# A change to a kernel

A Trainium2 kernel in raw Bass. Each change is traced through the code before it is run; then its result is given, and at the end why.

## The inputs

The reference program's inputs, by name, type and shape:

~~~text
x: float32 [8, 256, 512]
cond_2048: float32 [8, 512]
L0_cond_W_emb: float32 [512, 1024]
L0_cond_b_emb: float32 [1024]
L0_cond_g_norm: float32 [512]
L0_cond_W_qkv: float32 [512, 1536]
L0_cond_g_q: float32 [32]
L0_cond_g_k: float32 [32]
L0_cond_W_out: float32 [512, 512]
L1_cond_Wq: float32 [16, 256, 16]
L1_cond_Wk: float32 [16, 256, 16]
L1_cond_Wv: float32 [16, 256, 16]
L1_cond_Wo: float32 [256, 256]
~~~

## The kernel

This version passes the check below. Parts that the changes do not touch are left out, as marked.

~~~python
import concourse.bass as bass
from concourse import mybir
from contextlib import ExitStack
B, N, D, H, HD = 8, 256, 512, 16, 32
P = 128
NT = N // P
KC = D // P
G = 4
NG = H // G
NP = H // 2
S1, DK = 512, 16
ET, QT = N // P, S1 // P
SHIFT_ROW = 3 * HD
# ... lines 14 to 22 left out
MAX_T_SLOTS = {6: 1, 14: 0}
# ... lines 24 to 40 left out
def wait(eng, sem, value):
    if not isinstance(value, int) or value > 0:
        eng.wait_ge(sem, value)
def maxima_of(slot, k, batch, slots):
    heads = slots.get(slot, ())[k:k + 1] if batch is not None else ()
    return [h for h in heads if h is not None]
def settle(eng, count, batch):
    if not isinstance(batch, int):
        eng.sem_inc(count, 1)
def f32(ap):
    return ap.bitcast(F32)
def build(nc, x, cond, W_emb, b_emb, g_norm, W_qkv, g_q, g_k, W_out, L1_Wq, L1_Wk, L1_Wv, L1_Wo, out):
    ctx = ExitStack()
    with ctx:
        def sb(name, shape, dt=F32, where=ctx):
            return where.enter_context(nc.sbuf_tensor(name, shape, dt))
        def sem(name):
            return ctx.enter_context(nc.semaphore(name))
        wqkv_hi = sb("wqkv_hi", [P, KC, 3 * D], F32R)
        wqkv_lo = sb("wqkv_lo", [P, KC, 3 * D], F32R)
        wout_hi = sb("wout_hi", [P, KC, D], F32R)
        wout_lo = sb("wout_lo", [P, KC, D], F32R)
        ident_r = sb("ident_r", [P, P], F32R)
        ident = ident_r[:].bitcast(F32)
        gain_bc = sb("gain_bc", [P, HD])
        eps_col = sb("eps_col", [P, 1])
        cond_T = sb("cond_T", [P, B, KC])
        biasgain_T = sb("biasgain_T", [P, 12])
        mod_all = sb("mod_all", [P, B, 2 * KC])
        mod_cur = sb("mod_cur", [P, 2 * KC])
        wq1 = sb("wq1", [P, ET, 112])
# ... lines 72 to 86 stand in the diff
        k_stack = sb("k_stack", [SHIFT_ROW + 1, H, N], F32R)
        qk_raw = sb("qk_raw", [P, NT, 2, D])
        o_hi = sb("o_hi", [P, NG, N], F32R)
        o_lo = sb("o_lo", [P, NG, N], F32R)
        v_raw = sb("v_raw", [P, NT, D])
        e = [sb(f"e{k}", [P, NT, N]) for k in range(2)]
        head_ms = sb("head_ms", [P, 4, H])
        head_y = sb("head_y", [P, 4, H])
        head_t = sb("head_t", [P, H])
        x_in = sb("x_in", [P, NT, D])
        x_ms = sb("x_ms", [P, NT])
        x_y = sb("x_y", [P, NT])
        x_t = sb("x_t", [P, NT])
        xn_T = sb("xn_T", [P, KC, N])
        squares = [xn_T[:, 2 * k:2 * k + 2].rearrange("p c n -> p (c n)") for k in range(2)]
        xn_hi = sb("xn_hi", [P, KC, N], F32R)
        xn_lo = sb("xn_lo", [P, KC, N], F32R)
        v_pad = sb("v_pad", [P, NT, NP, PAIR])
        maxima = sb("maxima", [P, 2, NT, H // 2])
# ... lines 106 to 111 stand in the diff
        q1 = sb("q1", [96, S1], F32R)[:]
        k1 = sb("k1", [96, S1], F32R)[:]
        head1_T = sb("head1_T", [2 * DK, S1])[:]
        kv1 = sb("kv1", [112, S1])
        sums1 = kv1[0:4 * DK]
        v1 = sb("v1", [P, QT, P], F32R)
        e1 = [sb(f"e1_{k}", [P, S1]) for k in range(2)]
        min1 = sb("min1", [P, QT])
        e1_hi = sb("e1_hi", [P, QT, P], F32R)
        e1_lo = sb("e1_lo", [P, QT, P], F32R)
        def bank(name):
            return ctx.enter_context(nc.psum_tensor(name, [P, 512], F32))
        ps_logit = [bank(f"ps_logit{k}") for k in range(2)]
# ... lines 125 to 139 stand in the diff
            sem, ["p_proj1", "p_vT", "p_score1", "p_eT", "p_o1", "p_out1"])
        a_xms, a_xln, a_xy, a_xnT, a_raw, a_sq, a_ln, a_y, a_v, a_hi, a_stack, a_e, a_ohi = map(
            sem, ["a_xms", "a_xln", "a_xy", "a_xnT", "a_raw", "a_sq", "a_ln", "a_y", "a_v", "a_hi",
                  "a_stack", "a_e", "a_ohi"])
        a_oln, a_oy = map(sem, ["a_oln", "a_oy"])
        a_q1, a_vT, a_v1, a_e1, a_e1hi, a_sums = map(sem, ["a_q1", "a_vT", "a_v1", "a_e1", "a_e1hi", "a_sums"])
        v_ms, v_nt, v_y, v_qkn, v_stack, v_max, v_shift, v_oy, v_o, v_x1 = map(
            sem, ["v_ms", "v_nt", "v_y", "v_qkn", "v_stack", "v_max", "v_shift", "v_oy", "v_o",
                  "v_x1"])
        v_q1, v_k1, v_v1, v_score1, v_e1lo, v_head1, v_x2 = map(
            sem, ["v_q1", "v_k1", "v_v1", "v_score1", "v_e1lo", "v_head1", "v_x2"])
        g_mod, g_xhi, g_xlo, g_kgain, g_split, g_olo = map(
            sem, ["g_mod", "g_xhi", "g_xlo", "g_kgain", "g_split", "g_olo"])
        g_vpad, g_xn, g_x = map(sem, ["g_vpad", "g_xn", "g_x"])
        g_pad0, g_pad, g_k1hi, g_k1lo = map(sem, ["g_pad0", "g_pad", "g_k1hi", "g_k1lo"])
        passed_pool, passed_sp, passed_dve, passed_pe = map(
            sem, ["passed_pool", "passed_sp", "passed_dve", "passed_pe"])
        block = ctx.enter_context(nc.Block())
        def steps(eng, step):
# ... lines 159 to 162 left out
            with eng.Fori(2, B - 2) as i:
                step(i - 2, i - 1, i, i + 1, i + 2)
            step(B - 4, B - 3, B - 2, B - 1, None)
            step(B - 3, B - 2, B - 1, None, None)
            step(B - 2, B - 1, None, None, None)
            step(B - 1, None, None, None, None)
        @block.sync
        def _(sp):
            sp.dma_start(cond_in[:], cond).then_inc(s_cond, 16)
            sp.dma_start(rows_in[0:8, :], b_emb.rearrange("(c p) -> c p", p=P)).then_inc(s_rows, 16)
            sp.dma_start(rows_in[8:12, :], g_norm.rearrange("(c p) -> c p", p=P)).then_inc(s_rows, 16)
            w_emb_v = W_emb.rearrange("(c p) n -> p c n", p=P)
            def load_x(n):
                if not isinstance(n, int) or n > 0:
                    sp.wait_ge(p_xT, at(n, 2, 0))
                settle(sp, passed_sp, n)
# ... lines 179 to 185 stand in the diff
                sp.dma_start(gq_bc[:], g_q.partition_broadcast(P)).then_inc(s_gains, 16)
                sp.dma_start(gk_bc[:], g_k.partition_broadcast(P)).then_inc(s_gains, 16)
                sp.dma_start(w_out_in[:], W_out.rearrange("(c p) n -> p c n", p=P)).then_inc(s_wout, 16)
                for k in range(2):
                    sp.dma_start(wo1_in[k * DK:(k + 1) * DK],
                                 L1_Wo.rearrange("(j i) n -> i j n", i=DK)).then_inc(s_wo1, 16)
                for k, w in enumerate((L1_Wq, L1_Wk, L1_Wv)):
                    sp.dma_start(w1_in[:, k], w[1].rearrange("(e p) d -> p e d", p=P)).then_inc(s_w1, 16)
            def shift_rows(half, batch):
                wait(sp, v_shift, at(batch, 2, half + 1))
                settle(sp, passed_sp, batch)
                h0 = half * (H // 2)
                wait(sp, p_logit, at(batch, H, -(H // 2)) if half == 0 else at(batch, H, 0))
                settle(sp, passed_sp, batch)
                for t in range(NT):
                    sp.dma_start(
                        f32(q_stack[SHIFT_ROW:SHIFT_ROW + 1, h0:h0 + H // 2, t * P:(t + 1) * P]),
                        f32(shift_T[half][t * (H // 2):(t + 1) * (H // 2), :]),
                    ).then_inc(s_shift[half], 16)
            def step(r, l, b, f, n):
                if n is not None:
# ... lines 207 to 212 stand in the diff
                    wait(sp, v_k1, at(l, 1, 0))
                    settle(sp, passed_sp, l)
                    wait(sp, g_pad, at(l, 1, 0))
                    settle(sp, passed_sp, l)
                    sp.dma_start(mask_bc[:], cond[l].partition_broadcast(P)).then_inc(s_mask, 16)
                if r is not None:
                    sp.wait_ge(v_x2, at(r, 2, 2))
                    settle(sp, passed_sp, r)
                    sp.dma_start(out[r].rearrange("(t p) d -> p t d", p=P), x1[:]).then_inc(s_out, 16)
                if l is not None:
                    wait(sp, s_out, at(l, 16, 0))
                    settle(sp, passed_sp, l)
                    sp.dma_start(x1[:], x[l].rearrange("(t p) d -> p t d", p=P)).then_inc(s_resid, 16)
# ... lines 226 to 229 left out
            steps(sp, step)
            sp.wait_ge(s_out, 16 * B)
        @block.gpsimd
        def _(pool):
# ... lines 234 to 238 left out
            g.memset(v_pad[:], 0.0).then_inc(s_const, 1)
            pool.wait_ge(s_const, 5)
            g.affine_select(out=ident_r[:], in_=ident_zero, compare_op=ALU.not_equal, fill=1.0, base=0,
                            pattern=[[-1, P]], channel_multiplier=1).then_inc(s_ident, 1)
            for k in (2, 6):
                g.memset(v_pad[:, :, :, k * HD:(k + 1) * HD], 1.0).then_inc(s_const, 1)
            def copy(dst, src):
                return g.tensor_scalar(dst, src, 1.0, 0.0, ALU.mult, ALU.add)
            def gains():
                pool.wait_ge(s_gains, 32)
                g.tensor_tensor(gain_bc[:], gq_bc[:], gk_bc[:], ALU.mult).then_inc(s_gain, 1)
# ... lines 250 to 255 stand in the diff
                    g.tensor_tensor(block_c, block_c, ident, ALU.add).then_inc(s_wdiag, 1)
            def layer1_weights():
                pool.wait_ge(s_w1, 48)
                for k in range(3):
                    g.tensor_copy(wq1[:, :, 32 * k:32 * k + DK], w1_in[:, 0]).then_inc(s_w1sb, 1)
                    g.tensor_copy(wk1[:, :, 32 * k:32 * k + DK], w1_in[:, 1]).then_inc(s_w1sb, 1)
                g.tensor_copy(wq1[:, :, 96:96 + DK], w1_in[:, 2]).then_inc(s_w1sb, 1)
            def modulation(n):
                wait(pool, a_xnT, at(n, 4, 0))
                settle(pool, passed_pool, n)
                pool.wait_ge(s_mod, 2)
# ... lines 267 to 283 left out
            def x_split(n):
                pool.wait_ge(a_xnT, at(n, 4, 4))
                settle(pool, passed_pool, n)
                if not isinstance(n, int) or n > 0:
# ... lines 288 to 291 left out
                g.tensor_tensor(xn_lo[:], xn_T[:], f32(xn_hi[:]), ALU.subtract).then_inc(g_xlo, 1)
            def v_place(f, part):
                pool.wait_ge(a_v, at(f, 2, 2))
                settle(pool, passed_pool, f)
                wait(pool, p_o, at(f, H, -4) if part == 0 else at(f, H, 0))
                settle(pool, passed_pool, f)
                pairs = slice(0, 6) if part == 0 else slice(6, NP)
                for t in range(NT):
                    src = v_raw[:, t].rearrange("p (m k d) -> p m k d", k=2, d=HD)
                    for k in range(2):
                        ins = copy(v_pad[:, t, pairs, 4 * k * HD:(4 * k + 1) * HD], src[:, pairs, k])
                ins.then_inc(g_vpad, 1)
            def k_gain(f, t):
                pool.wait_ge(a_sq, at(f, 4, 2 * t + 2))
                k = qk_raw[:, t, 1].rearrange("p (h d) -> p h d", d=HD)
                gain = gain_bc[:].unsqueeze(1).to_broadcast([P, H, HD])
                g.tensor_tensor(k, k, gain, ALU.mult).then_inc(g_kgain, 1)
            def split(f, j):
# ... lines 310 to 314 left out
                g.tensor_tensor(dst[:, :, lo * HD:(lo + 1) * HD], val, f32(dst[:, :, 0:HD]),
                                ALU.subtract).then_inc(g_split, 1)
                copy(dst[:, :, again * HD:(again + 1) * HD], f32(dst[:, :, 0:HD])).then_inc(g_split, 1)
            def o_lo_part(b, grp):
                pool.wait_ge(a_ohi, at(b, NG, grp + 1))
                g.tensor_tensor(o_lo[:, grp], o_n[grp % 2][:], f32(o_hi[:, grp]), ALU.subtract).then_inc(g_olo, 1)
# ... lines 321 to 325 left out
                g.tensor_scalar(pad_bias[:], mask_bc[:], -1.0, 1.0, ALU.mult, ALU.add).then_inc(g_pad0, 1)
                pool.wait_ge(g_pad0, at(l, 1, 1))
                settle(pool, passed_pool, l)
                g.tensor_scalar(pad_bias[:], pad_bias[:], NEG, 0.0, ALU.mult, ALU.add).then_inc(g_pad, 1)
            def k1_split(l):
                pool.wait_ge(v_k1, at(l, 1, 1))
                settle(pool, passed_pool, l)
                copy(k1, kv1[0:96]).then_inc(g_k1hi, 1)
                pool.wait_ge(g_k1hi, at(l, 1, 1))
                g.tensor_tensor(k1[64:96], kv1[64:96], f32(k1[64:96]), ALU.subtract).then_inc(g_k1lo, 1)
                pool.wait_ge(g_k1lo, at(l, 1, 1))
# ... lines 337 to 343 stand in the diff
                for s in range(H):
                    if b is not None and s == 0:
                        v_place(b, 1)
                    if l is not None and s == 1:
                        o_lo_part(l, NG - 1)
                    if f is not None and s in (1, 3):
                        k_gain(f, s // 2)
                    if f is not None and s in HI_SLOTS:
                        split(f, HI_SLOTS[s])
                    if l is not None and s == 4:
                        mask_bias(l)
                    if l is not None and s == 9:
                        k1_split(l)
                    if b is not None and s in O_SPLIT_SLOTS:
                        o_lo_part(b, O_SPLIT_SLOTS[s])
                    if n is not None and s == 8 and not (isinstance(n, int) and n == 0):
                        x_normalise(n)
                        modulation(n)
                    if n is not None and s == 12:
# ... lines 363 to 378 stand in the diff
            def x_squares(n, t):
                act.wait_ge(s_x, at(n, 16, 16))
                wait(act, g_x, at(n, 2, 0))
                wait(act, v_ms, at(n, 4, 0))
                a.activation(xn_T[:, 2 * t:2 * t + 2].rearrange("p c n -> p (c n)"), x_in[:, t], ACT.Square,
                             scale=D ** -0.5, accum_out=x_ms[:, t:t + 1]).then_inc(a_xms, 1)
            def x_rsqrt(n):
                act.wait_ge(a_xms, at(n, 2, 2))
                wait(act, g_x, at(n, 2, 0))
                a.activation(x_y[:], x_ms[:], ACT.Ln, bias=eps_col[:]).then_inc(a_xln, 1)
                act.wait_ge(a_xln, at(n, 1, 1))
                a.activation(x_y[:], x_y[:], ACT.Exp, scale=-0.5).then_inc(a_xy, 1)
            def modulate(n, j):
                act.wait_ge(g_mod, at(n, 1, 1))
                act.wait_ge(p_xT, at(n, 2, j + 1))
                for c in (2 * j, 2 * j + 1):
                    a.activation(xn_T[:, c], ps_a[:, (c % 2) * N:(c % 2 + 1) * N], ACT.Identity,
                                 scale=mod_cur[:, c:c + 1], bias=mod_cur[:, KC + c:KC + c + 1]).then_inc(a_xnT, 1)
            def qk_out(f, j):
# ... lines 398 to 400 left out
                a.activation(qk_raw[:, t, k], ps_a[:], ACT.Copy).then_inc(a_raw, 1)
# ... lines 402 to 415 left out
            def qk_hi(f, j):
# ... lines 417 to 419 left out
                a.activation(qk_split[:, k, t, :, 0:HD], qk_raw[:, t, k].rearrange("p (h d) -> p h d", d=HD),
                             ACT.Copy).then_inc(a_hi, 1)
            def v_out(f, t):
                act.wait_ge(p_qkv, at(f, 6, 5 + t))
                wait(act, g_vpad, at(f, 2, 0))
                a.activation(v_raw[:, t], ps_a[:], ACT.Copy).then_inc(a_v, 1)
            def stack_out(f, j, ps):
                grp, k, t = j // 4, j // 2 % 2, j % 2
                dst = (q_stack, k_stack)[k]
                act.wait_ge(p_stack, at(f, 4 * NG, j + 1))
                a.activation(dst[0:SHIFT_ROW, grp * G:(grp + 1) * G, t * P:(t + 1) * P],
                             ps[0:SHIFT_ROW, :].rearrange("p (h n) -> p h n", h=G), ACT.Copy).then_inc(a_stack, 1)
            def exp(b, h):
                act.wait_ge(p_logit, at(b, H, h + 1))
                wait(act, p_o, at(b, H, h - 1))
                a.activation(e[h % 2][:].rearrange("p t n -> p (t n)"), ps_logit[h % 2][:],
                             ACT.Exp).then_inc(a_e, 1)
            def o_reciprocal(b, pair):
                grp, k = pair // 2, pair % 2
                act.wait_ge(p_o, at(b, H, 2 * pair + 2))
                wait(act, g_olo, at(b, NG, grp - 1))
                o = o_n[grp % 2][k * 2 * HD:(k + 1) * 2 * HD, :]
                a.activation(o, ps_o[2 * HD:4 * HD, 0:N], ACT.Ln).then_inc(a_oln, 1)
                act.wait_ge(a_oln, at(b, NP, pair + 1))
                a.activation(o, o, ACT.Exp, scale=-1.0).then_inc(a_oy, 1)
            def o_hi_part(b, grp):
                act.wait_ge(v_o, at(b, NP, 2 * grp + 2))
                wait(act, p_wout, at(b, 2, 0))
                a.activation(o_hi[:, grp], o_n[grp % 2][:], ACT.Copy).then_inc(a_ohi, 1)
            def q1_out(l):
                act.wait_ge(p_proj1, at(l, 2, 1))
                wait(act, p_score1, at(l, 4, 0))
                a.activation(q1, ps_c[0:96, :], ACT.Copy, scale=-(DK ** -0.5)).then_inc(a_q1, 1)
                wait(act, p_vT, at(l, 1, 0))
                a.activation(kv1[96:112], ps_c[96:112, :], ACT.Copy).then_inc(a_vT, 1)
            def v1_hi(l):
                act.wait_ge(p_vT, at(l, 1, 1))
                wait(act, p_o1, at(l, 4, 0))
                a.activation(v1[:, :, 0:DK], ps_b[:, 0:QT * DK].rearrange("p (t d) -> p t d", d=DK),
                             ACT.Copy).then_inc(a_v1, 1)
# ... lines 460 to 463 left out
            def e1_hi_out(l, q):
                act.wait_ge(p_eT, at(l, 4, q + 1))
                wait(act, p_o1, at(l, 4, q))
                a.activation(e1_hi[:].rearrange("p t n -> p (t n)"), ps_b[:], ACT.Copy).then_inc(a_e1hi, 1)
            def sums1_out(l, q):
                act.wait_ge(p_o1, at(l, 4, q + 1))
                if q == 0:
                    act.wait_ge(g_k1lo, at(l, 1, 1))
                a.activation(sums1[:, q * P:(q + 1) * P], ps_c[0:4 * DK, 0:P], ACT.Copy).then_inc(a_sums, 1)
            def step(r, l, b, f, n):
                if n is not None and isinstance(n, int) and n == 0:
# ... lines 475 to 483 stand in the diff
                    if s == 0 and l is not None:
                        o_reciprocal(l, NP - 1)
                    if b is not None and s % 2 == 0 and s >= 2:
                        o_reciprocal(b, s // 2 - 1)
                    if r is not None and s == 0:
                        sums1_out(r, 3)
                    if l is not None and s in PV1_SLOTS:
                        sums1_out(l, PV1_SLOTS[s])
                    if f is not None and QKV_SLOTS.get(s, 9) < 4:
                        qk_out(f, QKV_SLOTS[s])
                    if f is not None and 4 <= QKV_SLOTS.get(s, 9) < 6:
                        v_out(f, QKV_SLOTS[s] - 4)
                    if b is not None and s in STACK3_SLOTS:
                        stack_out(b, STACK3_SLOTS[s][0], ps_b)
# ... lines 498 to 510 left out
                    if f is not None and QKV_SLOTS.get(s, 9) < 4:
                        qk_square(f, QKV_SLOTS[s])
                    if l is not None and s == 1:
                        o_hi_part(l, NG - 1)
                    if f is not None and s in HI_SLOTS:
                        qk_hi(f, HI_SLOTS[s])
                    if b is not None and s in O_SPLIT_SLOTS:
                        o_hi_part(b, O_SPLIT_SLOTS[s])
                    if n is not None and not (isinstance(n, int) and n == 0):
                        if s in (5, 6):
                            x_squares(n, s - 5)
                        if s == 7:
# ... lines 523 to 528 stand in the diff
            v = nc.vector
            dve.wait_ge(s_condT, 1)
            v.tensor_copy(cond_T[:].rearrange("p b c -> p c b"),
                          ps_a[:, 0:KC * B].rearrange("p (c b) -> p c b", b=B)).then_inc(s_condT_sb, 1)
# ... lines 533 to 539 stand in the diff
                dve.wait_ge(s_mod_b, 1)
                v.tensor_scalar(mod_all[:, :, 0:KC], mod_all[:, :, 0:KC], 1.0, None, ALU.add).then_inc(s_mod, 1)
# ... lines 542 to 552 stand in the diff
                dve.wait_ge(s_wo1, 32)
# ... lines 554 to 561 stand in the diff
                v.scalar_tensor_tensor(out=t, in0=ms, scalar=EPS, in1=t, op0=ALU.add, op1=ALU.mult).then_inc(count, 1)
                dve.wait_ge(count, seen(2))
                v.tensor_scalar(t, t, -0.5, 1.5, ALU.mult, ALU.add).then_inc(count, 1)
                dve.wait_ge(count, seen(3))
                return v.tensor_tensor(y, y, t, ALU.mult)
            def mean_squares(f, j):
                dve.wait_ge(a_sq, at(f, 4, j + 1))
                v.tensor_reduce(head_ms[:, j], squares[j % 2].rearrange("p (h d) -> p h d", d=HD),
                                AX.X, ALU.add).then_inc(v_ms, 1)
            def qk_norm(f, j):
                t, k = j // 2, j % 2
# ... lines 573 to 579 left out
                v.tensor_tensor(val, val, head_y[:, j].unsqueeze(2).to_broadcast([P, H, HD]),
                                ALU.mult).then_inc(v_qkn, 1)
            def stack_out(f, j, ps):
                grp, k, t = j // 4, j // 2 % 2, j % 2
                dst = (q_stack, k_stack)[k]
                dve.wait_ge(p_stack, at(f, 4 * NG, j + 1))
                v.tensor_copy(dst[0:SHIFT_ROW, grp * G:(grp + 1) * G, t * P:(t + 1) * P],
                              ps[0:SHIFT_ROW, :].rearrange("p (h n) -> p h n", h=G)).then_inc(v_stack, 1)
            def row_max(b, h):
                dve.wait_ge(p_max, at(b, H, h + 1))
                v.tensor_reduce(maxima[:, h // 8, :, h % 8], ps_max[h % 2][:].rearrange("p (t n) -> p t n", t=NT),
                                AX.X, ALU.max).then_inc(v_max, 1)
            def shift_out(batch, half):
                dve.wait_ge(p_maxT, at(batch, 2, half + 1))
                wait(dve, s_shift[half], at(batch, 32, 0))
                v.tensor_scalar(shift_T[half][:], (ps_a, ps_b)[half][0:H, 0:P], -1.0, None, ALU.mult).then_inc(v_shift, 1)
            def o_norm(b, pair):
# ... lines 597 to 599 left out
                sums, dens = ps_o[0:2 * HD, 0:N], ps_o[2 * HD:4 * HD, 0:N]
# ... lines 601 to 606 left out
            def x1_out(l, t):
                dve.wait_ge(p_wout, at(l, 2, t + 1))
                dve.wait_ge(s_resid, at(l, 16, 16))
                v.tensor_tensor(x1[:, t], ps_c[:], x1[:, t], ALU.add).then_inc(v_x1, 1)
            def q1_lo(l):
                dve.wait_ge(a_q1, at(l, 1, 1))
                dve.wait_ge(a_vT, at(l, 1, 1))
                v.scalar_tensor_tensor(out=q1[32:64], in0=ps_c[32:64, :], scalar=-(DK ** -0.5),
                                       in1=f32(q1[32:64]), op0=ALU.mult, op1=ALU.subtract).then_inc(v_q1, 1)
            def k1_mask(l):
# ... lines 617 to 619 left out
                v.tensor_tensor(kv1[0:96], ps_b[0:96, :], mask_bc[0:96, :], ALU.mult).then_inc(v_k1, 1)
            def v1_lo(l):
                dve.wait_ge(a_v1, at(l, 1, 1))
                v.tensor_tensor(v1[:, :, DK:2 * DK], ps_b[:, 0:QT * DK].rearrange("p (t d) -> p t d", d=DK),
                                f32(v1[:, :, 0:DK]), ALU.subtract).then_inc(v_v1, 1)
            def score1(l, q):
# ... lines 626 to 629 left out
                v.tensor_tensor_reduce(out=e1[q % 2][:], in0=ps_c[:], in1=pad_bias[:], scale=1.0, scalar=3e38,
                                       op0=ALU.add, op1=ALU.min, accum_out=min1[:, q:q + 1]).then_inc(v_score1, 1)
            def e1_lo_out(l, q):
                dve.wait_ge(a_e1hi, at(l, 4, q + 1))
                v.tensor_tensor(e1_lo[:].rearrange("p t n -> p (t n)"), ps_b[:],
                                f32(e1_hi[:]).rearrange("p t n -> p (t n)"), ALU.subtract).then_inc(v_e1lo, 1)
            def head1_out(l, q):
                cols = slice(q * P, (q + 1) * P)
                dve.wait_ge(a_sums, at(l, 4, q + 1))
                wait(dve, p_out1, at(l, 2, 0))
                v.reciprocal(head1_T[:, cols], sums1[2 * DK:4 * DK, cols]).then_inc(v_head1, 1)
                dve.wait_ge(v_head1, at(l, 12, 3 * q + 1))
                v.tensor_tensor(head1_T[:, cols], head1_T[:, cols], sums1[0:2 * DK, cols], ALU.mult).then_inc(v_head1, 1)
                dve.wait_ge(v_head1, at(l, 12, 3 * q + 2))
                v.tensor_tensor(head1_T[:, cols], head1_T[:, cols], mask_bc[0:2 * DK, cols],
                                ALU.mult).then_inc(v_head1, 1)
            def x2_out(r, t):
                dve.wait_ge(p_out1, at(r, 2, t + 1))
                v.tensor_tensor(x1[:, t], (ps_b, ps_c)[t][:], x1[:, t], ALU.add).then_inc(v_x2, 1)
# ... lines 649 to 657 stand in the diff
                    for h in maxima_of(s, 0, f, MAX_SLOTS):
                        row_max(f, h)
                    if s == 6 and b is not None:
                        shift_out(b, 1)
                    if l is not None and s == 0:
                        o_norm(l, NP - 1)
                    if b is not None and s % 2 == 0 and s >= 2:
                        o_norm(b, s // 2 - 1)
                    if r is not None and s == 2:
                        head1_out(r, 3)
                    if f is not None and s in NORM_SLOTS:
                        qk_norm(f, NORM_SLOTS[s])
                    if f is not None and QKV_SLOTS.get(s, 9) < 4:
                        mean_squares(f, QKV_SLOTS[s])
                    if l is not None and s in WOUT_SLOTS:
                        x1_out(l, WOUT_SLOTS[s])
                    if r is not None and s == 3:
                        x2_out(r, 0)
                        x2_out(r, 1)
                    if l is not None:
                        if s == 9:
                            k1_mask(l)
                        if s == 10:
# ... lines 681 to 704 stand in the diff
            mm, tr = nc.tensor.matmul, nc.tensor.transpose
            pe.wait_ge(s_ident, 1)
            pe.wait_ge(s_cond, 16)
            pe.wait_ge(s_rows, 32)
            for c in range(KC):
                tr(ps_a[:, c * B:(c + 1) * B], cond_in[:, c * P:(c + 1) * P], ident[0:B, 0:B])
# ... lines 711 to 722 stand in the diff
                for n in range(part * half, (part + 1) * half):
# ... lines 724 to 730 stand in the diff
                freed[name] = (reader, value)
                return {"a": ps_a, "b": ps_b, "c": ps_c}[name]
            def x_T(n, j):
                ps = use("a", a_xnT, at(n, 4, 2 * j + 2))
                pe.wait_ge(g_x, at(n, 2, 2))
                for c in range(2):
                    for t in range(NT):
                        ins = tr(ps[:, c * N + t * P:c * N + (t + 1) * P],
                                 x_in[:, t, (2 * j + c) * P:(2 * j + c + 1) * P], ident)
                ins.then_inc(p_xT, 1)
            def qkv_product(f, j, part):
# ... lines 742 to 746 left out
                ins = product3(ps_a, xn_hi, xn_lo, wqkv_hi, wqkv_lo, slice(t * P, (t + 1) * P),
                               slice(k * D, (k + 1) * D), part)
                if part == 1:
                    ins.then_inc(p_qkv, 1)
            def out_product(l, t, part):
# ... lines 752 to 754 left out
                ins = product3(ps_c, o_hi, o_lo, wout_hi, wout_lo, slice(t * P, (t + 1) * P), slice(0, D), part)
                if part == 1:
                    ins.then_inc(p_wout, 1)
            def stack(f, j):
# ... lines 759 to 762 left out
                for h in range(G):
                    ins = tr(ps[0:SHIFT_ROW, h * P:(h + 1) * P].bitcast(F32R), qk_split[:, k, t, grp * G + h, :],
                             ident_r[:])
                ins.then_inc(p_stack, 1)
            def max_logits(b, h):
                wait(pe, v_max, at(b, H, h - 1))
                pe.wait_ge(a_stack, at(b, 8, 2 * (h // G + 1)))
                pe.wait_ge(v_stack, at(b, 8, 2 * (h // G + 1)))
                for t in range(NT):
                    ins = mm(ps_max[h % 2][:, t * N:(t + 1) * N], q_stack[0:SHIFT_ROW, h, t * P:(t + 1) * P],
                             k_stack[0:SHIFT_ROW, h, :], start=True, stop=True)
                ins.then_inc(p_max, 1)
            def max_T(batch, half):
                ps = use("ab"[half], v_shift, at(batch, 2, half + 1))
                pe.wait_ge(v_max, at(batch, H, (half + 1) * (H // 2)))
                tr(ps[0:H, 0:P], maxima[:, half].rearrange("p t h -> p (t h)"), ident).then_inc(p_maxT, 1)
            def logits(b, h):
                wait(pe, a_e, at(b, H, h - 1))
                pe.wait_ge(s_shift[h // 8], at(b, 32, 32))
                for t in range(NT):
                    ins = mm(ps_logit[h % 2][:, t * N:(t + 1) * N], k_stack[:, h, t * P:(t + 1) * P],
                             q_stack[:, h, :], start=True, stop=True)
                ins.then_inc(p_logit, 1)
            def weighted_v(b, h):
# ... lines 787 to 789 left out
                pe.wait_ge(a_e, at(b, H, h + 1))
                pe.wait_ge(g_vpad, at(b, 2, 1 if pair < 6 else 2))
                for t in range(NT):
                    lhsT = v_pad[:, t, pair, odd * ODD:odd * ODD + P]
                    ins = mm(ps_o[:, 0:N], lhsT, e[h % 2][:, t, :],
                             start=(odd == 0 and t == 0), stop=(odd == 1 and t == NT - 1))
                ins.then_inc(p_o, 1)
            def project1(l, k):
# ... lines 798 to 800 left out
                for t in range(ET):
                    ins = mm(ps[0:m, :], w[:, t, :], x1[:, t, :], start=(t == 0), stop=(t == ET - 1))
                ins.then_inc(p_proj1, 1)
            def v1_T(l):
# ... lines 805 to 807 left out
                for t in range(QT):
                    ins = tr(ps[:, t * DK:(t + 1) * DK], kv1[96:112, t * P:(t + 1) * P], ident[96:112, 96:112])
                ins.then_inc(p_vT, 1)
            def scores1(l, q):
# ... lines 812 to 814 left out
                mm(ps[:], q1[:, q * P:(q + 1) * P], k1, start=True, stop=True).then_inc(p_score1, 1)
            def e1_transposes(l, q):
                ps = use("b", v_e1lo, at(l, 4, q + 1))
                pe.wait_ge(a_e1, at(l, 4, q + 1))
                for t in range(QT):
                    ins = tr(ps[:, t * P:(t + 1) * P], e1[q % 2][:, t * P:(t + 1) * P], ident)
                ins.then_inc(p_eT, 1)
            def weighted_v1(l, q):
# ... lines 823 to 825 left out
                for t in range(QT):
                    mm(ps[:, 0:P], v1[:, t, :], e1_hi[:, t, :], start=(t == 0), stop=False)
                    ins = mm(ps[:, 0:P], v1[:, t, :], e1_lo[:, t, :], start=False, stop=(t == QT - 1))
                ins.then_inc(p_o1, 1)
            def out1(r, t):
                ps = use("bc"[t], v_x2, at(r, 2, t + 1))
                pe.wait_ge(v_head1, at(r, 12, 12))
                mm(ps[:], wo1[:, t * P:(t + 1) * P], head1_T, start=True, stop=True).then_inc(p_out1, 1)
            def step(r, l, b, f, n):
                if n is not None and isinstance(n, int) and n == 0:
                    modulation_product()
                if b is not None:
                    freed["a"] = (v_shift, at(b, 2, 1))
                if r is not None:
                    freed["b"] = (v_e1lo, at(r, 4, 4))
                    freed["c"] = (a_sums, at(r, 4, 3))
# ... lines 842 to 851 stand in the diff
                        if f is not None and s in QKV_SLOTS:
                            qkv_product(f, QKV_SLOTS[s], part)
                        if l is not None and s in WOUT_SLOTS:
                            out_product(l, WOUT_SLOTS[s], part)
                    def stacks(k):
                        if b is not None and s in STACK3_SLOTS:
                            stack(b, STACK3_SLOTS[s][k])
                        if f is not None and s in STACK_SLOTS:
                            stack(f, STACK_SLOTS[s][k])
                    def maxima_products(k):
# ... lines 862 to 865 left out
                    if b is not None:
                        logits(b, s)
                    if b is not None and s >= 1:
                        weighted_v(b, s - 1)
                    if l is not None and s == 0:
                        weighted_v(l, H - 1)
                    if b is not None and MAX_T_SLOTS.get(s) == 1:
                        max_T(b, 1)
                    products(0)
                    maxima_products(0)
                    if r is not None and s == 0:
# ... lines 877 to 882 stand in the diff
                    stacks(0)
                    if l is not None and s == 10:
                        v1_T(l)
                    if l is not None and s in E1T_SLOTS:
                        e1_transposes(l, E1T_SLOTS[s])
                    if r is not None and s == 3:
                        out1(r, 0)
                        out1(r, 1)
                    maxima_products(1)
                    if l is not None:
# ... lines 893 to 900 stand in the diff
_INS = ['x', 'cond_2048', 'L0_cond_W_emb', 'L0_cond_b_emb', 'L0_cond_g_norm', 'L0_cond_W_qkv', 'L0_cond_g_q',
        'L0_cond_g_k', 'L0_cond_W_out', 'L1_cond_Wq', 'L1_cond_Wk', 'L1_cond_Wv', 'L1_cond_Wo']
_OUT = ((B, N, D), 'float32')
def kernel(**inputs):
    import numpy as _np
    import concourse.bacc as _bacc
    from concourse import mybir as _mybir
    from concourse.bass_utils import run_bass_kernel_spmd as _run
    nc = _bacc.Bacc("TRN2", target_bir_lowering=False, num_devices=1)
    arrays, args = {}, []
# ... lines 911 to 919 left out
~~~

## The check

Each version is built for the chip and then run in the instruction-level simulator with its race detector on. The run must end, and the outputs must be finite and agree with the reference within bounds. A version can fail by a data race, a semaphore race, a deadlock, NaN or inf, wrong values, a read of memory that it has not written, or a refusal by the build. The simulator fills memory that was never written with NaN and refuses most reads of bytes that still belong to an earlier tile.

## Change 1, to the kernel above

~~~diff
--- before.py
+++ after.py
@@ -72,15 +72,13 @@
         wk1 = sb("wk1", [P, ET, 96])
         wo1 = sb("wo1", [2 * DK, N])[:]
         staging = ExitStack()
-        wo1_in = sb("wo1_in", [2 * DK, H, N], F32, staging)
-        w1_in = sb("w1_in", [P, 3, ET, DK], F32, staging)
         gq_bc = sb("gq_bc", [P, HD], F32, staging)
         gk_bc = sb("gk_bc", [P, HD], F32, staging)
-        w_out_in = sb("w_out_in", [P, KC, D], F32, staging)
         w_emb_in = sb("w_emb_in", [P, KC, 2 * D], F32, staging)
         w_qkv_in = sb("w_qkv_in", [P, KC, 3 * D], F32, staging)
         rows_in = sb("rows_in", [12, P], F32, staging)
         cond_in = sb("cond_in", [B, D], F32, staging)
+        mod_rows = sb("mod_rows", [B, 2 * D], F32, staging)
         staging.close()
         qk_split = sb("qk_split", [P, 2, NT, H, 3 * HD], F32R)
         q_stack = sb("q_stack", [SHIFT_ROW + 1, H, N], F32R)
@@ -106,6 +104,11 @@
         shift_T = [sb(f"shift_T{k}", [H, P], F32R) for k in range(2)]
         o_n = [sb(f"o_n{k}", [P, N]) for k in range(2)]
         ident_zero = o_n[0][:, 0:P]
+        late_staging = ExitStack()
+        wo1_in = sb("wo1_in", [2 * DK, H, N], F32, late_staging)
+        w_out_in = sb("w_out_in", [P, KC, D], F32, late_staging)
+        w1_in = sb("w1_in", [P, 3, ET, DK], F32, late_staging)
+        late_staging.close()
         x1 = sb("x1", [P, NT, D])
         mask_bc = sb("mask_bc", [P, S1])
         pad_bias = sb("pad_bias", [P, S1])
@@ -125,15 +128,17 @@
         ps_max = [bank(f"ps_max{k}") for k in range(2)]
         ps_o = bank("ps_o")
         ps_a, ps_b, ps_c = bank("ps_a"), bank("ps_b"), bank("ps_c")
-        s_cond, s_rows, s_wemb, s_wout, s_wo1, s_w1, s_gains = map(
-            sem, ["s_cond", "s_rows", "s_wemb", "s_wout", "s_wo1", "s_w1", "s_gains"])
+        s_cond, s_rows, s_wout, s_wo1, s_w1, s_gains = map(
+            sem, ["s_cond", "s_rows", "s_wout", "s_wo1", "s_w1", "s_gains"])
+        s_wemb = [sem(f"s_wemb{k}") for k in range(KC)]
         s_wqkv = [sem(f"s_wqkv{k}") for k in range(KC)]
         s_x, s_resid, s_mask, s_out = map(sem, ["s_x", "s_resid", "s_mask", "s_out"])
         s_shift = [sem(f"s_shift{k}") for k in range(2)]
         s_const, s_ident, s_condT, s_condT_sb, s_mod_ps, s_mod_b, s_mod, s_wsplit, s_w1sb, s_wo1sb, s_gain = map(
             sem, ["s_const", "s_ident", "s_condT", "s_condT_sb", "s_mod_ps", "s_mod_b", "s_mod", "s_wsplit",
                   "s_w1sb", "s_wo1sb", "s_gain"])
-        s_whi, s_ones, s_wdiag = sem("s_whi"), sem("s_ones"), sem("s_wdiag")
+        s_mod_rows, s_modT = sem("s_mod_rows"), sem("s_modT")
+        s_whi, s_ones, s_ones1, s_wdiag = sem("s_whi"), sem("s_ones"), sem("s_ones1"), sem("s_wdiag")
         p_xT, p_qkv, p_stack, p_max, p_maxT, p_logit, p_o, p_wout = map(
             sem, ["p_xT", "p_qkv", "p_stack", "p_max", "p_maxT", "p_logit", "p_o", "p_wout"])
         p_proj1, p_vT, p_score1, p_eT, p_o1, p_out1 = map(
@@ -179,7 +184,7 @@
                 sp.dma_start(x_in[:], x[n].rearrange("(t p) d -> p t d", p=P)).then_inc(s_x, 16)
             def load_weights():
                 for c in range(KC):
-                    sp.dma_start(w_emb_in[:, c], w_emb_v[:, c]).then_inc(s_wemb, 16)
+                    sp.dma_start(w_emb_in[:, c], w_emb_v[:, c]).then_inc(s_wemb[c], 16)
                 w_qkv_v = W_qkv.rearrange("(c p) n -> p c n", p=P)
                 for c in range(KC):
                     sp.dma_start(w_qkv_in[:, c], w_qkv_v[:, c]).then_inc(s_wqkv[c], 16)
@@ -207,6 +212,10 @@
                     load_x(n)
                     if isinstance(n, int) and n == 0:
                         load_weights()
+                if l is not None and isinstance(l, int) and l == 0:
+                    sp.wait_ge(s_wsplit, KC + 1)
+                    sp.wait_ge(s_wo1sb, 1)
+                    sp.wait_ge(s_w1sb, 7)
                 if l is not None:
                     wait(sp, v_head1, at(l, 12, 0))
                     settle(sp, passed_sp, l)
@@ -250,6 +259,12 @@
                 pool.wait_ge(s_gain, 1)
                 g.tensor_scalar(gain_bc[:], gain_bc[:], HD ** -0.5, 0.0, ALU.mult, ALU.add).then_inc(s_gain, 1)
                 pool.wait_ge(s_gain, 2)
+            def stack_ones():
+                pool.wait_ge(s_mod_ps, 2 * KC)
+                pool.wait_ge(s_wsplit, KC)
+                g.memset(f32(k_stack[SHIFT_ROW:SHIFT_ROW + 1, :, :]), 1.0).then_inc(s_ones, 1)
+                pool.wait_ge(s_ones, 1)
+            def out_diagonal():
                 pool.wait_ge(s_wout, 16)
                 for c in range(KC):
                     block_c = w_out_in[:, c, c * P:(c + 1) * P]
@@ -337,7 +352,7 @@
             def step(r, l, b, f, n):
                 if f is not None and isinstance(f, int) and f == 0:
                     gains()
-                    layer1_weights()
+                    stack_ones()
                 if n is not None and isinstance(n, int) and n == 0:
                     x_normalise(n)
                     modulation(n)
@@ -363,16 +378,18 @@
                         x_split(n)
                     if f is not None and s == PLACE_SLOT:
                         v_place(f, 0)
+                if f is not None and isinstance(f, int) and f == 0:
+                    out_diagonal()
+                    layer1_weights()
             steps(pool, step)
         @block.scalar
         def _(act):
             a = nc.scalar
             a.preload_act_table_set("natural_log_exp_and_others")
             act.wait_ge(s_const, 7)
-            def weights_hi():
-                for c in range(KC):
-                    act.wait_ge(s_wqkv[c], 16)
-                    a.activation(wqkv_hi[:, c], w_qkv_in[:, c], ACT.Copy).then_inc(s_whi, 1)
+            def weights_hi(c):
+                act.wait_ge(s_wqkv[c], 16)
+                a.activation(wqkv_hi[:, c], w_qkv_in[:, c], ACT.Copy).then_inc(s_whi, 1)
             def wout_hi_part():
                 act.wait_ge(s_wdiag, KC)
                 a.activation(wout_hi[:], w_out_in[:], ACT.Copy).then_inc(s_whi, 1)
@@ -475,9 +492,8 @@
                     x_squares(n, 0)
                     x_squares(n, 1)
                     x_rsqrt(n)
-                    weights_hi()
-                if f is not None and isinstance(f, int) and f == 0:
-                    wout_hi_part()
+                    weights_hi(0)
+                    weights_hi(1)
                 for s in range(H):
                     if b is not None:
                         exp(b, s)
@@ -523,6 +539,11 @@
                             x_rsqrt(n)
                     if n is not None and s in XT_SLOTS:
                         modulate(n, XT_SLOTS[s])
+                if n is not None and isinstance(n, int) and n == 0:
+                    weights_hi(2)
+                    weights_hi(3)
+                if f is not None and isinstance(f, int) and f == 0:
+                    wout_hi_part()
             steps(act, step)
         @block.vector
         def _(dve):
@@ -533,7 +554,11 @@
             v.tensor_copy(biasgain_T[:], ps_a[:, 64:76]).then_inc(s_condT_sb, 1)
             def all_modulations():
                 dve.wait_ge(s_condT_sb, 2)
-                dve.wait_ge(s_mod_ps, 1)
+                dve.wait_ge(s_mod_ps, 2 * KC)
+                for half in range(2):
+                    v.tensor_copy(mod_rows[:, half * D:(half + 1) * D],
+                                  (ps_b, ps_c)[half][0:B, :]).then_inc(s_mod_rows, 1)
+                dve.wait_ge(s_modT, 1)
                 v.tensor_tensor(mod_all[:].rearrange("p b c -> p c b"),
                                 ps_b[:, 0:2 * KC * B].rearrange("p (c b) -> p c b", b=B),
                                 biasgain_T[:, 0:8].unsqueeze(2).to_broadcast([P, 8, B]), ALU.add).then_inc(s_mod_b, 1)
@@ -542,11 +567,9 @@
                 dve.wait_ge(s_mod, 1)
                 v.tensor_tensor(mod_all[:, :, 0:KC], mod_all[:, :, 0:KC],
                                 biasgain_T[:, 8:12].unsqueeze(1).to_broadcast([P, B, KC]), ALU.mult).then_inc(s_mod, 1)
-            def weights_lo():
-                for c in range(KC):
-                    dve.wait_ge(s_whi, c + 1)
-                    v.tensor_tensor(wqkv_lo[:, c], w_qkv_in[:, c], f32(wqkv_hi[:, c]),
-                                    ALU.subtract).then_inc(s_wsplit, 1)
+            def weights_lo(c):
+                dve.wait_ge(s_whi, c + 1)
+                v.tensor_tensor(wqkv_lo[:, c], w_qkv_in[:, c], f32(wqkv_hi[:, c]), ALU.subtract).then_inc(s_wsplit, 1)
             def more_weights():
                 dve.wait_ge(s_whi, KC + 1)
                 v.tensor_tensor(wout_lo[:], w_out_in[:], f32(wout_hi[:]), ALU.subtract).then_inc(s_wsplit, 1)
@@ -554,8 +577,8 @@
                 v.tensor_reduce(wo1, wo1_in[:].rearrange("i j n -> i n j"), AX.X, ALU.add).then_inc(s_wo1sb, 1)
                 dve.wait_ge(s_wsplit, KC + 1)
                 dve.wait_ge(s_wo1sb, 1)
-                v.memset(f32(k_stack[SHIFT_ROW:SHIFT_ROW + 1, :, :]), 1.0).then_inc(s_ones, 1)
-                v.memset(f32(v1[:, :, 2 * DK:]), 1.0).then_inc(s_ones, 1)
+                dve.wait_ge(s_w1sb, 7)
+                v.memset(f32(v1[:, :, 2 * DK:]), 1.0).then_inc(s_ones1, 1)
             def newton(y, ms, t, count, seen):
                 v.tensor_tensor(t, y, y, ALU.mult).then_inc(count, 1)
                 dve.wait_ge(count, seen(1))
@@ -649,9 +672,10 @@
             def step(r, l, b, f, n):
                 if n is not None and isinstance(n, int) and n == 0:
                     all_modulations()
-                    weights_lo()
-                if f is not None and isinstance(f, int) and f == 0:
-                    more_weights()
+                    weights_lo(0)
+                    weights_lo(1)
+                    weights_lo(2)
+                    weights_lo(3)
                 for s in range(H):
                     for h in maxima_of(s, 0, b, MAX3_SLOTS):
                         row_max(b, h)
@@ -681,24 +705,26 @@
                             v1_lo(l)
                         if s in E1T_SLOTS:
                             e1_lo_out(l, E1T_SLOTS[s])
+                    if s == 14 and f is not None:
+                        shift_out(f, 0)
                     for h in maxima_of(s, 1, b, MAX3_SLOTS):
                         row_max(b, h)
                     for h in maxima_of(s, 1, f, MAX_SLOTS):
                         row_max(f, h)
                     if l is not None and s in SCORE1_SLOTS:
                         score1(l, SCORE1_SLOTS[s])
-                    if l is not None and s == 8:
-                        q1_lo(l)
-                    if s == 14 and f is not None:
-                        shift_out(f, 0)
                     if l is not None and s in (14, 15):
                         head1_out(l, s - 14)
                     if b is not None and s in STACK3_SLOTS:
                         stack_out(b, STACK3_SLOTS[s][1], ps_c)
                     if f is not None and s in STACK_SLOTS:
                         stack_out(f, STACK_SLOTS[s][1], ps_b if s < 12 else ps_a)
+                    if l is not None and s == 8:
+                        q1_lo(l)
                     if r is not None and s == 0:
                         head1_out(r, 2)
+                if f is not None and isinstance(f, int) and f == 0:
+                    more_weights()
             steps(dve, step)
         @block.tensor
         def _(pe):
@@ -711,12 +737,15 @@
             tr(ps_a[:, 64:76], rows_in[0:12, :], ident[0:12, 0:12]).then_inc(s_condT, 1)
             def modulation_product():
                 pe.wait_ge(s_condT_sb, 2)
-                pe.wait_ge(s_wemb, 16 * KC)
+                for c in range(KC):
+                    pe.wait_ge(s_wemb[c], 16)
+                    for half in range(2):
+                        mm((ps_b, ps_c)[half][0:B, :], cond_T[:, :, c], w_emb_in[:, c, half * D:(half + 1) * D],
+                           start=(c == 0), stop=(c == KC - 1)).then_inc(s_mod_ps, 1)
+                pe.wait_ge(s_mod_rows, 2)
                 for m in range(2 * KC):
-                    for c in range(KC):
-                        ins = mm(ps_b[:, m * B:(m + 1) * B], w_emb_in[:, c, m * P:(m + 1) * P], cond_T[:, :, c],
-                                 start=(c == 0), stop=(c == KC - 1))
-                ins.then_inc(s_mod_ps, 1)
+                    ins = tr(ps_b[:, m * B:(m + 1) * B], mod_rows[:, m * P:(m + 1) * P], ident[0:B, 0:B])
+                ins.then_inc(s_modT, 1)
             def product3(ps, a_hi_, a_lo_, w_hi_, w_lo_, toks, cols, part):
                 todo = [(a, w, c) for c in range(KC) for a, w in ((a_hi_, w_hi_), (a_lo_, w_hi_), (a_hi_, w_lo_))]
                 half = len(todo) // 2
@@ -724,7 +753,7 @@
                     a, w, c = todo[n]
                     ins = mm(ps[:], a[:, c, toks], w[:, c, cols], start=(n == 0), stop=(n == len(todo) - 1))
                 return ins
-            freed = {"a": (s_condT_sb, 2), "b": (s_mod_b, 1), "c": None}
+            freed = {"a": (s_condT_sb, 2), "b": (s_mod_b, 1), "c": (s_mod_rows, 2)}
             def use(name, reader, value):
                 if freed[name] is not None:
                     wait(pe, *freed[name])
@@ -842,10 +871,11 @@
                 if f is not None and isinstance(f, int) and f == 0:
                     pe.wait_ge(s_wsplit, KC)
                 if b is not None and isinstance(b, int) and b == 0:
-                    pe.wait_ge(s_ones, 2)
+                    pe.wait_ge(s_ones, 1)
                 if l is not None and isinstance(l, int) and l == 0:
                     pe.wait_ge(s_wsplit, KC + 1)
                     pe.wait_ge(s_w1sb, 7)
+                    pe.wait_ge(s_ones1, 1)
                     pe.wait_ge(s_wo1sb, 1)
                 for s in range(H):
                     def products(part):
@@ -877,6 +907,8 @@
                         weighted_v1(r, 3)
                     if l is not None and s in PV1_SLOTS:
                         weighted_v1(l, PV1_SLOTS[s])
+                    if f is not None and MAX_T_SLOTS.get(s) == 0:
+                        max_T(f, 0)
                     products(1)
                     if l is not None and s in PROJ1_SLOTS:
                         project1(l, PROJ1_SLOTS[s])
@@ -893,8 +925,6 @@
                         if s in SCORE1_SLOTS:
                             scores1(l, SCORE1_SLOTS[s])
                     stacks(1)
-                    if f is not None and MAX_T_SLOTS.get(s) == 0:
-                        max_T(f, 0)
                     if n is not None and s in XT_SLOTS:
                         x_T(n, XT_SLOTS[s])
             steps(pe, step)
~~~

### Trace

1. Hunks in order.
   - Allocation: `wo1_in`, `w_out_in` and `w1_in` leave `staging`. `mod_rows` [8,1024] joins it.
   - `late_staging` overlays `x1` and what follows it.
   - Semaphores: `s_wemb` becomes four; `s_mod_rows`, `s_modT` and `s_ones1` are new.
   - SP: per-chunk W_emb increments, and three waits before layer 1 of batch 0.
   - Pool: `stack_ones` and `out_diagonal` are new; `layer1_weights` moves to the end of the f=0 step.
   - ACT: `weights_hi(c)` is split, with chunks 2 and 3 after the n=0 loop; `wout_hi_part` moves to the end of f=0.
   - DVE: copies into `mod_rows`; `more_weights` moves to the end of f=0; `shift_out(f,0)` comes earlier; `q1_lo` comes later in its slot.
   - PE: modulation is computed as rows in `ps_b`/`ps_c` and then transposed; `s_ones` and `s_ones1` waits; `max_T(f,0)` moves before `products(1)`.

2. Modulation product. For c=0..3, `mm((ps_b, ps_c)[half][0:B, :], cond_T[:, :, c], ...)` has K=128, M=8, N=512 fp32, which is one bank of 2 KiB. The two open groups lie in different banks, so one `start` does not clear the other's bits. There are 8 increments, and DVE waits `s_mod_ps, 2 * KC` = 8. Each chunk waits its own `s_wemb[c]` at 16, so a neighbouring DMA cannot fill the count. Legal and complete.

3. Does the transpose into `ps_b` overwrite rows still being read? DVE copies both banks and increments `s_mod_rows` twice. PE waits 2 before `tr(ps_b[:, m*B:(m+1)*B], mod_rows[:, m*P:(m+1)*P], ident[0:B,0:B])`. For m=0 this gives columns 0..7, for m=7 columns 56..63, matching the reader's `(c b)` view. `s_modT` reaches 1 after the last, and the Trainium skill's tensor page says matmuls complete in program order. DVE waits for it before the add. `freed["c"] = (s_mod_rows, 2)` and `freed["b"] = (s_mod_b, 1)` cover the next users.

4. Early overlay, assuming stack-like allocation, bytes per partition:
   - `gq_bc` 0..128, `gk_bc` 128..256, `w_emb_in` to 16640, `w_qkv_in` to 41216, `rows_in` to 41728, `cond_in` to 43776, `mod_rows` to 47872.
   - Over it: `qk_split` 0..24576, `q_stack` to 40960, `k_stack` to 57344.

   `stack_ones` writes partition 96 from byte 40960, so it meets 256 bytes of W_qkv chunk 3. Its `s_wsplit, KC` = 4 follows DVE's last read, which itself waited `s_whi` 4. `rows_in`, `cond_in` and `mod_rows` do not reach partition 96. PE waits `s_ones, 1` before full `logits` of b=0; `max_logits` uses rows 0..95 only.

5. Are the other `k_stack` writes ordered after `mod_rows`? They follow `p_stack`, which follows PE's transposes in order. The products before them follow PE's `s_wsplit, KC`, so W_qkv and W_emb have been read as well.

6. `gq_bc` now lies at bytes 0..127, exactly under `qk_split[:, 0, 0, 0, 0:HD]`, which `qk_hi(0, 0)` writes on ACT. Its reader is Pool's `gains`. Previously DVE's `more_weights` at the start of f=0 waited `s_whi` 5, hence `s_wdiag` 4, hence Pool past `gains`, before any normalisation. That blanket is gone. Pool's `k_gain` follows `gains`, so a normalisation waiting for `g_kgain` would order the write. Whether `qk_norm(0, 0)` or `qk_hi` carries such a wait is in lines left out. For the q half the printed lines neither close it nor show it open. It stays a real residual risk.

7. Late overlay: `wo1_in` 0..16384, `w_out_in` to 24576, `w1_in` to 24960. Over it: `x1` 0..4096, `mask_bc` to 6144, `pad_bias` to 8192, `q1`, `k1`, `head1_T`, `kv1` to 16384, `v1` to 18432, the two `e1` to 22528, then `min1`, `e1_hi`, `e1_lo`. First writes:
   - SP's DMAs to `mask_bc` and `x1` at l=0 come after `s_wsplit` 5, `s_wo1sb` 1, `s_w1sb` 7, all three readers' ends.
   - The `v1` memset waits the same three.
   - PE waits all of them plus `s_ones1`, and `q1`, `kv1` and the rest descend from its layer-1 products, except `pad_bias`, which Pool writes after SP's load of `mask_bc`.

   This overlay closes.

8. Deadlock in n=0? DVE runs `all_modulations`, then `weights_lo(2)` waits `s_whi` 3. ACT gives that after its loop, where `modulate(0, j)` needs `g_mod` and `p_xT`. Pool's modulation needs `s_mod` 2, already issued by DVE before `weights_lo`. No printed Pool or PE wait there returns to `s_wsplit`. No cycle.

9. End of f=0: Pool `out_diagonal` gives `s_wdiag` 4, ACT gives `s_whi` 5, DVE gives `s_wsplit` 5 and `s_wo1sb` 1, Pool gives `s_w1sb` 7. None waits on a b=0 product. SP's new waits stand at l=0, two steps later, and PE's too. No cycle here either.

10. `max_T(f,0)` at slot 14 waits `v_max` at 8 for its batch. DVE emits `shift_out` after the index-0 maxima and before index 1; PE likewise has `maxima_products(0)` before and `(1)` after. Head 7 must be in index 0 of slot 14 or earlier; `MAX_SLOTS` is left out. The two engines moved consistently.

11. Bank a: the next step sets `freed["a"] = (v_shift, at(b, 2, 1))`, so no stack or product may use a after the moved `max_T`, nor may a QKV product straddle it at slot 14. `stack_out` uses `ps_a` for s≥12, so this depends on `STACK_SLOTS` and `QKV_SLOTS`, both left out. No printed line shows a slot 14 entry there.

12. `q1_lo` after `stack_out` at slot 8 keeps its `a_q1` and `a_vT` waits. Later users of bank c must wait its increment, and DVE's order only delays it. PE's stacks at that slot precede on DVE now. No cycle is visible.

13. Weighing: the new modulation path, both overlays' main writes and the weight counts close by printed waits. Ranked risks are `gq_bc` under `qk_hi(0,0)` (a race), then bank a after the moved `max_T`. Neither is shown to be open. The riskiest access with a visible close is SP's load into `x1`/`mask_bc`, closed by `sp.wait_ge(s_wsplit, KC + 1)` and its two companions. The forecast is a pass, with a data race the likeliest alternative.

Verdict before the run: it passes the check (chance of passing: 62 in 100).

### Result

The version failed with a data race.

~~~text
RaceCondition: Single-core race (core 0)
WRITE(qk_split) without proper synchronization with prior op READ(gq_bc) which is Pool instruction #24, but this WRITE is only synchronized with Pool instructions through #23.
Prior Instruction I-255 :  PL TensorTensor wait:S[s_gains]>=32 out=[dt.float32@gain_bc_set:[[32, 128], [1, 32]]] in=[dt.float32@gq_bc_set:[[32, 128], [1, 32]], dt.float32@gk_bc_set:[[32, 128], [1, 32]]] op=AluOpType.mult  update:S[s_gain]++1
Current Instruction I-731 : ACT Activation wait:S[v_qkn]>=1 out=[dt.float32r@qk_split_set:[[6144, 128], [96, 16], [1, 32]]] in=[dt.float32@qk_raw_set:[[2048, 128], [1, 512]], 0, 1, 0] func=ActivationFunctionType.Copy  update:S[a_hi]++1
~~~

## Trying a fix

Step 6 found it: Pool #24 (I-255, in `gains`) reads `gq_bc`, and ACT's I-731, the first `qk_hi`, writes `qk_split` over it without being ordered after that read. `v_qkn` >= 1 carries Pool only through #23. ACT needs the completion of `gains`, which `s_gain` counts.

~~~diff
--- before.py
+++ after.py
@@ -495,4 +495,6 @@
                     weights_hi(0)
                     weights_hi(1)
+                if f is not None and isinstance(f, int) and f == 0:
+                    act.wait_ge(s_gain, 2)
                 for s in range(H):
                     if b is not None:
~~~

ACT now passes both `gains` instructions before any `qk_hi`, so the reads of `gq_bc` and `gk_bc` precede every write over them. `s_gain` ends at 2, and Pool needs only `s_gains` 32 there, placed before its other f=0 work, so no cycle arises. No space is added. The remaining risk is a fault this message hid, chiefly bank a after the moved `max_T`, which rests on left-out slot tables. A pass is likely. Chance of passing: 80 in 100.

The patched version passed the check.

The run confirms that `act.wait_ge(s_gain, 2)` closes the reported race and that no further fault appears in the check; the patched version was not run on a chip. The patch cures the fault and keeps every line of the change. It gives up a possible overlap: ACT's whole f=0 slot loop, not only `qk_hi`, now starts after both `gains` instructions. Only the first of the two reads `gq_bc` and `gk_bc`, so a wait for `s_gain` at 1 would already order the writes after those reads; the try asked for more than ACT needs.

## Why change 1 failed

The rule is the message's: a write must be synchronized with the prior read of the same bytes. The Trainium skill's overview calls unsynchronized access by independent engines a real hazard, so a chip can take a wrong gain; how often is not run.

Before the change ACT's f=0 step began with `wout_hi_part()`, whose `act.wait_ge(s_wdiag, KC)` met increments that Pool issued after its own waits in `gains()`. The change moved that call to the end of the step. It also took `wo1_in` and `w1_in` from in front of `gq_bc`: with the stack-like allocation of step 4, the start of `gq_bc` moved from byte 16768, in the k half of `qk_split`, to byte 0, in the q half that `qk_hi(0, 0)` writes.

The trace in hindsight. Step 6 found the right bytes, writer and reader, then let the fault go. It asked for "a normalisation waiting for `g_kgain`" and left the q half as residual risk, and step 13 forecast a pass.

Printed code argued against such a guard. `k_gain` works on `qk_raw[:, t, 1]` only, and its own wait is `a_sq` at `2 * t + 2`, so it concerns the k half. `qk_hi(0, 0)` is k=0, with no use for `gain_bc`, so no reason to wait on Pool there.

Step 6 named the lost protection through DVE's `more_weights` and overlooked the direct one, ACT's own `wout_hi_part()`, moved in the same diff.

Step 11's suspicion, bank a after the moved `max_T`, was not reported. The patched version keeps that order unchanged, and it passed.

To carry over. When a block with waits is moved later, list every buffer overlaid on reused staging space whose last read those waits had ordered, at its address after the change. Then check the first writer of each half (here q, not only k) for a wait that reaches that read.
